# A change to a kernel

A Trainium2 kernel in raw Bass. Each change is traced through the code before it is run; then its result is given, and at the end why.

## The inputs

The reference program's inputs, by name, type and shape:

~~~text
L0_attn_x: float32 [16, 512, 128]
L0_attn_Wq: float32 [128, 128]
L0_attn_bq: float32 [128]
L0_attn_Wkd: float32 [128, 64]
L0_attn_bkd: float32 [64]
L0_attn_Wku: float32 [32, 256]
L0_attn_bku: float32 [256]
L0_attn_Wo: float32 [128, 128]
L0_attn_bo: float32 [128]
L0_ffn_w_gate: int32 [384, 128]
L0_ffn_w_up: int32 [384, 128]
L0_ffn_w_down: int32 [128, 384]
L1_attn_w_qkv: float32 [128, 384]
L1_attn_w_out: float32 [128, 128]
L1_attn_b_out: float32 [128]
L1_ffn_W_up: float32 [64, 1024]
L1_ffn_A_up: float32 [64, 64, 32]
L1_ffn_B_up: float32 [64, 64, 32]
L1_ffn_scale_up: float32 [1]
L1_ffn_bias_up: float32 [4096]
L1_ffn_W_down: float32 [64, 4096]
L1_ffn_A_down: float32 [64, 32, 64]
L1_ffn_B_down: float32 [64, 32, 64]
L1_ffn_scale_down: float32 [1]
L1_ffn_bias_down: float32 [1024]
~~~

## The kernel

This version passes the check below. Parts that the changes do not touch are left out, as marked.

~~~python
from contextlib import ExitStack
import numpy as np
import concourse.bass as bass
from concourse import mybir
F32 = mybir.dt.float32
BF16 = mybir.dt.bfloat16
I32 = mybir.dt.int32
U32 = mybir.dt.uint32
ALU = mybir.AluOpType
ACT = mybir.ActivationFunctionType
AX = mybir.AxisListType
P = 128
D = 128
RUN = 64
TOK = P * RUN
CH = 4
NCH = RUN // CH
HID = 384
HB = HID // P
EPS = 1e-5
BATCH, SEQ, HEADS, HD = 16, 512, 16, 8
# ... lines 22 to 31 left out
    def sb(self, name, shape, dt=F32):
        return self.stack.enter_context(self.nc.sbuf_tensor(f"{self.name}_{name}", shape, dt))
# ... lines 34 to 44 left out
    def link(ins):
        n[0] += 1
        ins.then_inc(sem, 1)
        eng.wait_ge(sem, n[0])
    return link
def pass_waits(eng, sem):
    eng.sem_inc(sem, 1)
def setup(nc, keep, a):
    with Stage(nc, "setup") as st:
# ... lines 54 to 84 left out
        def _(dve):
            dve.wait_ge(loaded_w, 48)
            for n in ("gate", "up", "down"):
                nc.vector.tensor_scalar(deq[n][:, :, :].rearrange("p h d -> p (h d)"), raw[n][:, :],
                                        1.0 / 127.0, None, ALU.mult).then_inc(dequantized, 1)
# ... lines 90 to 100 left out
def layer_norm_stats(nc, keep, name):
    x, mean, rstd = keep["x"], keep["mean"], keep["rstd"]
    with Stage(nc, name) as st:
# ... lines 104 to 108 left out
        def _(dve):
# ... lines 110 to 124 left out
            nc.vector.tensor_tensor(var[:, :], var[:, :], diff[:, :], ALU.add).then_inc(var_ready, 1)
# ... lines 126 to 134 left out
def ffn(nc, keep, name):
    x, ident = keep["x"], keep["ident"]
    with Stage(nc, name) as st:
# ... lines 138 to 140 left out
        hT = [st.sb(f"hT{k}", [P, HB, CH * P]) for k in range(2)]
        turn_ps, down_ps = st.ps("turn", [P, CH, P]), st.ps("downp", [P, CH, D])
# ... lines 143 to 145 left out
        silu_ready, h_ready, down_ready, added = (st.sem(n) for n in ("silu_ready", "h_ready", "down_ready", "added"))
        block = st.block()
        @block.vector
        def _(dve):
# ... lines 150 to 155 left out
            def hidden(c, k, ring=True):
                if ring:
                    dve.wait_ge(down_ready, c - 1)
                for h in range(HB):
                    dve.wait_ge(silu_ready, c * HB + h + 1)
                    nc.vector.tensor_tensor(hT[k][:, h, :], silu[h][:, :], up_ps[h][:, :], ALU.mult)\
                      .then_inc(h_ready, 1)
            def add(c):
                dve.wait_ge(down_ready, c + 1)
                xs = x[:, bass.ds(c * CH, CH), :]
                nc.vector.scalar_tensor_tensor(out=xs, in0=down_ps[:, :, :], scalar=0.5, in1=xs,
                                               op0=ALU.mult, op1=ALU.add).then_inc(added, 1)
# ... lines 168 to 188 left out
        def _(pe):
# ... lines 190 to 196 left out
            def gate_up(c, k, ring=True):
                pe.wait_ge(xnT_ready, c + 1)
                for h in range(HB):
                    if ring:
                        pe.wait_ge(h_ready, (c - 1) * HB + h + 1)
# ... lines 202 to 204 left out
            def down(c, k, ring=True):
                pe.wait_ge(h_ready, (c + 1) * HB)
# ... lines 207 to 233 left out
        def _(act):
            def copy_turned(c, k, ring=True):
# ... lines 236 to 238 left out
                nc.scalar.copy(xnT[k][:, :], turn_ps[:, :, :].rearrange("p a b -> p (a b)")).then_inc(xnT_ready, 1)
            def gates(c, ring=True):
                for h in range(HB):
                    act.wait_ge(gated, c * HB + h + 1)
                    if ring:
                        act.wait_ge(h_ready, (c - 1) * HB + h + 1)
# ... lines 245 to 267 left out
def mla_project(nc, keep, a, st0, name):
    x, ident = keep["x"], keep["ident"]
    xnT, q_dram, k_dram, v_dram = st0
    with Stage(nc, name + "t") as st:
        xn = [st.sb(f"xn{k}", [P, CH, D]) for k in range(2)]
        turn_ps = [st.ps(f"turn{k}", [P, CH, P]) for k in range(2)]
        xn_ready, turned, copied = (st.sem(n) for n in ("xn_ready", "turned", "copied"))
# ... lines 275 to 290 left out
        def _(pe):
            def turn(c, k, ring=True):
                pe.wait_ge(xn_ready, c + 1)
                if ring:
                    pe.wait_ge(copied, c - 1)
# ... lines 296 to 304 left out
        def _(act):
            with act.Fori(0, NCH // 2) as j:
                for k in range(2):
                    c = 2 * j + k
                    act.wait_ge(turned, c + 1)
                    nc.scalar.copy(xnT_runs[:, :, bass.ds(c * CH, CH)].rearrange("d p t -> d t p"),
                                   turn_ps[k][:, :, :]).then_inc(copied, 1)
            act.wait_ge(copied, NCH)
    with Stage(nc, name + "p") as st:
# ... lines 314 to 320 left out
        part = [[st.sb(f"{n}part{k}", [P, 3, SEQ], BF16) for k in range(2)] for n in "qk"]
# ... lines 322 to 338 left out
        def _(sp):
# ... lines 340 to 347 left out
            def store(b, k, first):
                for n, (dram, order) in enumerate(((q_dram, Q_PART), (k_dram, K_PART))):
                    sp.wait_ge(part3, 2 * b + n + 1)
                    for s in range(SLOTS):
                        sp.dma_start(dram[:, 16 * s:16 * s + 16, bass.ds(b * SEQ, SEQ)],
                                     part[n][k][:, order[s], :]).then_inc(parts_stored[k], 16)
# ... lines 354 to 360 left out
        def _(pool):
# ... lines 362 to 367 left out
            def split(b, k, first):
                for n in range(2):
# ... lines 370 to 372 left out
                    nc.gpsimd.tensor_tensor(rest1[n][k][:, :], whole[n][k][:, :], part[n][k][:, 0, :],
                                            ALU.subtract).then_inc(left1, 1)
                for n in range(2):
                    pool.wait_ge(part2, 2 * b + n + 1)
                    nc.gpsimd.tensor_tensor(rest2[n][k][:, :], rest1[n][k][:, :], part[n][k][:, 1, :],
                                            ALU.subtract).then_inc(left2, 1)
            batches(pool, split)
        @block.scalar
        def _(act):
            def evacuate(b, k, first):
# ... lines 383 to 388 left out
                for n, (ps, mm) in enumerate(((q_ps, q_mm), (k_ps, k_mm))):
# ... lines 390 to 392 left out
                    if n == 0:
                        nc.scalar.activation(whole[n][k][:, :], ps[:, :], ACT.Identity, bias=bq[:, 0:1],
                                             scale=HD ** -0.5).then_inc(whole_ready, 1)
# ... lines 396 to 401 left out
        def _(dve):
            dve.wait_ge(wloaded, 96)
            nc.vector.tensor_scalar(bq[:, :], bq[:, :], HD ** -0.5, None, ALU.mult).then_inc(scaled, 1)
            def work(b, k, first):
# ... lines 406 to 410 left out
                for n in range(2):
# ... lines 412 to 414 left out
                    nc.vector.tensor_copy(part[n][k][:, 0, :], whole[n][k][:, :]).then_inc(part1, 1)
# ... lines 416 to 419 left out
                for n in range(2):
                    dve.wait_ge(left1, 2 * b + n + 1)
                    nc.vector.tensor_copy(part[n][k][:, 1, :], rest1[n][k][:, :]).then_inc(part2, 1)
                for n in range(2):
                    dve.wait_ge(left2, 2 * b + n + 1)
                    nc.vector.tensor_copy(part[n][k][:, 2, :], rest2[n][k][:, :]).then_inc(part3, 1)
# ... lines 426 to 457 left out
def mla_attend(nc, keep, a, st0, name):
    ident, identb = keep["ident"], keep["identb"]
    xnT, q_dram, k_dram, v_dram = st0
    with Stage(nc, name) as st:
# ... lines 462 to 481 left out
        cleared, consts = st.sem("cleared"), st.sem("consts")
# ... lines 483 to 488 left out
        link_sem, mstack_ready, m_turned, m_ready = (st.sem(n) for n in ("link", "mstack_ready", "m_turned", "m_ready"))
# ... lines 490 to 505 left out
        def _(sp):
            sp.wait_ge(cleared, 4)
            def load(i, k):
# ... lines 509 to 520 left out
                if g == 2:
                    if there(i, k - 8):
                        sp.wait_ge(v_ready, 2 * i + par - 1)
                        pass_waits(sp, sp_passed)
# ... lines 525 to 571 left out
        def _(dve):
# ... lines 573 to 589 left out
            def split_max(i, k):
# ... lines 591 to 593 left out
                top, rest, parts = mx[k % 2], mrest[k % 2], mstack[k % 2]
# ... lines 595 to 605 left out
                nc.vector.tensor_copy(parts[:, :, :, 2], rest[:, :, :]).then_inc(mstack_ready, 1)
            def divide(i, k):
# ... lines 608 to 616 left out
                nc.vector.tensor_tensor(
                    out_tok[:, :, g * 32:g * 32 + 32].rearrange("p b (h c) -> p b h c", h=4), raw[:, :, :, 0:HD],
                    recip[:, :, :].unsqueeze(3).broadcast_to([P, NKB, 4, HD]), ALU.mult).then_inc(tok_ready, 1)
            dve.wait_ge(consts, 7)
# ... lines 621 to 626 left out
        def _(pool):
# ... lines 628 to 632 left out
            for k in range(2):
                nc.gpsimd.memset(v_aug[k][:, :, :, :], 0.0).then_inc(consts, 1)
                nc.gpsimd.memset(mstack[k][:, :, :, :], 0.0).then_inc(consts, 1)
            nc.gpsimd.memset(mask_q[:, :], 0.0).then_inc(consts, 1)
            nc.gpsimd.memset(mask_k[:, :], 0.0).then_inc(consts, 1)
            pool.wait_ge(consts, 6)
            nc.gpsimd.affine_select(out=mask_q[:, :], in_=mask_q[:, :], compare_op=ALU.is_ge, fill=NEG, base=0,
                                    pattern=[[-1, P]], channel_multiplier=1).then_inc(consts, 1)
            nc.gpsimd.affine_select(out=mask_k[:, :], in_=mask_k[:, :], compare_op=ALU.is_ge, fill=NEG, base=0,
                                    pattern=[[1, P]], channel_multiplier=-1).then_inc(consts, 1)
            for k in range(2):
                nc.gpsimd.memset(v_aug[k][:, :, :, HD:HD + 1], 1.0).then_inc(consts, 1)
            pool.wait_ge(heads_ready, 1)
            def keys(i, k):
# ... lines 647 to 650 left out
                if there(i, k - 8):
                    pool.wait_ge(score_mm, (s - 7) * NEX)
                    pass_waits(pool, pool_passed)
# ... lines 654 to 658 left out
                if g == 2:
                    pool.wait_ge(v_loaded[par], 16 * (i + 1))
                    if there(i, k - 8):
                        pool.wait_ge(values_mm, 8 * i + 4 * par - 4)
                        pass_waits(pool, pool_passed)
# ... lines 664 to 666 left out
            pool.wait_ge(consts, 10)
            steps(pool, keys)
            pool.wait_ge(bo_loaded, 16)
            nc.gpsimd.tensor_tensor(keep["x"][:, :, :], keep["x"][:, :, :],
                                    bo[:, :].unsqueeze(1).broadcast_to([P, RUN, D]), ALU.add).then_inc(x_biased, 1)
            pool.wait_ge(x_biased, 1)
        @block.tensor
        def _(pe):
            pe.wait_ge(consts, 10)
# ... lines 676 to 784 left out
def mla_output(nc, keep, a, st0, name):
    x, outT = keep["x"], st0[0]
    with Stage(nc, name) as st:
# ... lines 788 to 805 left out
        def _(dve):
            for c in range(NCH):
                dve.wait_ge(projected, c + 1)
                xs = x[:, c * CH:(c + 1) * CH, :]
                nc.vector.tensor_tensor(xs, xs, out_ps[c % 4][:, :, :], ALU.add).then_inc(added, 1)
            dve.wait_ge(added, NCH)
def mla(nc, keep, a, name):
    with ExitStack() as ctx:
        xnT = ctx.enter_context(nc.sbuf_tensor(f"{name}_xnT", [P, TOK], F32))
# ... lines 815 to 821 left out
E = 64
TOKS = 8
NS = RUN // TOKS
UI, UO = 32, 64
TAB = UI * UO
HALF = P // 2
MOE_TABLES = ("A_up", "B_up", "A_down", "B_down")
def moe_tables(nc, keep, a, tab, name):
    ident = keep["ident"]
    with Stage(nc, name) as st:
        raw = [st.sb(f"raw{k}", [P, TAB]) for k in range(2)]
# ... lines 833 to 839 stand in the diff
        zeroed, scaled, consts = st.sem("zeroed"), st.sem("scaled"), st.sem("consts")
        block = st.block()
        @block.sync
        def _(sp):
            sp.dma_start(router_up[:, :, :], a["L1_ffn_W_up"].rearrange("e (t d) -> e t d", t=TOKS)).then_inc(loaded_r, 16)
            for h in range(2):
                sp.dma_start(router_down[:, :, h, :], a["L1_ffn_W_down"].rearrange("e (h o p) -> e h o p", h=2, p=UO)[:, h])\
                  .then_inc(loaded_r, 16)
                sp.dma_start(bias_rows[:, h, :], a["L1_ffn_bias_up"].rearrange("(o p) -> o p", p=UO)).then_inc(loaded_r, 16)
            sp.dma_start(tab["bias_down"][:, :], a["L1_ffn_bias_down"].partition_broadcast(P)).then_inc(loaded_r, 16)
            sp.dma_start(tab["scale_up"][:, :], a["L1_ffn_scale_up"].partition_broadcast(P)).then_inc(loaded_r, 16)
            sp.dma_start(tab["scale_down"][:, :], a["L1_ffn_scale_down"].partition_broadcast(P)).then_inc(loaded_r, 16)
        @block.scalar
        def _(act):
            for n, w in enumerate(MOE_TABLES):
                if n >= 2:
                    act.wait_ge(split_done, n - 1)
                for h in range(2):
                    act.dma_start(raw[n % 2][h * HALF:(h + 1) * HALF, :],
                                  a["L1_ffn_" + w].rearrange("e o i -> e (o i)")).then_inc(loaded[n % 2], 16)
            for n in range(6):
                act.wait_ge(turned, n + 1)
# ... lines 862 to 868 stand in the diff
            act.wait_ge(copied, 6)
        @block.tensor
        def _(pe):
            pe.wait_ge(loaded_r, 8 * 16)
            for t in range(TOKS):
                mm = nc.tensor.transpose(turn_ps[0][:, t, :], router_up[:, t, :], ident[0:E, 0:E])
            mm.then_inc(turned, 1)
            nc.tensor.transpose(turn_ps[1][:, 0, :], bias_rows[:, :, :].rearrange("o h p -> o (h p)"),
                                ident[0:UO, 0:UO]).then_inc(turned, 1)
            for n in range(4):
                pe.wait_ge(copied, n + 1)
                for t in range(TOKS):
                    mm = nc.tensor.transpose(turn_ps[n % 2][:, t, :], router_down[:, n * TOKS + t, :, :].rearrange("e h p -> e (h p)"),
                                             ident[0:E, 0:E])
                mm.then_inc(turned, 1)
        @block.gpsimd
        def _(pool):
            nc.gpsimd.iota(tab["expert_no"][:, :, :], pattern=[[0, 2], [1, E]], base=0, channel_multiplier=0,
                           allow_small_or_imprecise_dtypes=True).then_inc(consts, 1)
            for n in ("spread", "pick_half", "pick0", "pick1"):
                nc.gpsimd.memset(tab[n][:, :], 0.0).then_inc(zeroed, 1)
            nc.gpsimd.memset(tab["euler"][:, :], float(np.e)).then_inc(zeroed, 1)
            pool.wait_ge(zeroed, 5)
            for b in range(2):
                nc.gpsimd.affine_select(out=tab["spread"][:, :], in_=tab["spread"][:, :], compare_op=ALU.not_equal,
                                        fill=1.0, base=-HALF * b, pattern=[[-1, HALF]], channel_multiplier=1)\
                  .then_inc(consts, 1)
                pool.wait_ge(consts, 2 + b)
        @block.vector
        def _(dve):
            link = chained(dve, link_sem)
            dve.wait_ge(zeroed, 5)
            for h in range(2):
                rows = slice(h * HALF, (h + 1) * HALF)
                link(nc.vector.memset(tab["pick_half"][rows, rows], 1.0))
                link(nc.vector.memset(tab["pick0"][rows, h * HALF:h * HALF + 32], 1.0))
                link(nc.vector.memset(tab["pick1"][rows, h * HALF + 32:(h + 1) * HALF], 1.0))
            dve.wait_ge(loaded_r, 8 * 16)
            link(nc.vector.tensor_scalar(tab["bias_down"][:, :], tab["bias_down"][:, :], 0.5, None, ALU.mult))
            link(nc.vector.tensor_scalar(tab["scale_down"][:, :], tab["scale_down"][:, :], 0.5, None, ALU.mult))
            for n, w in enumerate(MOE_TABLES):
                dve.wait_ge(loaded[n % 2], 32 * (n // 2 + 1))
                r, left, mid = raw[n % 2], rest[n % 2], second[n % 2]
                two, third = tab[w], tab[w + "3"]
                link(nc.vector.tensor_copy(two[:, :], r[:, :]))
                link(nc.vector.tensor_tensor(left[:, :], r[:, :], two[:, :], ALU.subtract))
                link(nc.vector.tensor_copy(mid[:, :], left[:, :]))
                link(nc.vector.tensor_copy(two[HALF:P, :], mid[HALF:P, :]))
                link(nc.vector.tensor_tensor(left[0:HALF, :], left[0:HALF, :], mid[0:HALF, :], ALU.subtract))
# ... lines 918 to 923 stand in the diff
        xn = st.sb("xn", [P, TOKS, D])
        xnT = st.sb("xnT", [P, TOKS, P])
        xsT = st.sb("xsT", [P, 32, 2, UI])
        Bu, Au = st.sb("Bu", [P, 32, UO]), st.sb("Au", [P, 32, UO])
        Zu = st.sb("Zu", [P, 32, UO])
        hT = [st.sb(f"hT{k}", [P, 2, 32, UO]) for k in range(2)]
        hR = st.sb("hR", [P, UI, P])
        Bd = st.sb("Bd", [P, 2, 32, 2, 32])
        Ad = st.sb("Ad", [P, 2, 32, 2, 32])
        ytok = xnT[:, :, :].rearrange("p t n -> p (t n)")
        lgT = st.sb("lgT", [P, P])
        lg, top, topi = st.sb("lg", [P, E]), st.sb("top", [P, 8]), st.sb("topi", [P, 8], U32)
        chosen, gap, ratio, den = st.sb("chosen", [P, 2]), st.sb("gap", [P, 1]), st.sb("ratio", [P, 1]), st.sb("den", [P, 1])
        prob = st.sb("prob", [P, 2])
        onehot = [st.sb(f"onehot{k}", [P, 2 * E], BF16) for k in range(2)]
        spreadp = st.sb("spreadp", [P, 2, HALF])
        ohTu = st.sb("ohTu", [P, 2, 2, 2, 32], BF16)
        ohTd = st.sb("ohTd", [P, 2, P], BF16)
        probu, probd = st.sb("probu", [P, HALF]), st.sb("probd", [P, 2, HALF])
        gat_ps = [st.ps(f"gat{k}", [P, 512]) for k in range(2)]
        z_ps = [st.ps(f"z{k}", [P, 8, UO]) for k in range(2)]
        y_ps = st.ps("y", [P, 32, 32])
# ... lines 946 to 952 stand in the diff
        y_flat = y_ps[:, :, :].rearrange("p a b -> p (a b)")
        h_ps = [y_flat[:, b * 512:(b + 1) * 512].rearrange("p (n o) -> p n o", n=8) for b in range(2)]
        def turns(eng, one):
            one(-1, 1)
# ... lines 957 to 964 left out
        def has(s, d):
            return not isinstance(s, int) or 0 <= s + d < NS
        def before(s, j, up):
            if not isinstance(s, int) or 0 < s < NS:
                return 2 * up * s - up + j
            return j if s == 0 else 2 * up * NS - 2 * up + j
        def uses(s, j):
            if isinstance(s, int) and s == -1:
                return j - 2
            return 5 * s + 1 + j - (3 if isinstance(s, int) and s == NS else 0)
        def routing(s, down):
            if isinstance(s, int) and s == -1:
# ... lines 977 to 981 left out
        def _(pe):
            def gather(s, j):
                if j < 16:
                    m, w, q = j // 8, "BA"[j // 4 % 2], j % 4
                    if j % 4 == 0 and m == 0:
                        pe.wait_ge(S["free0"], uses(s - 1, 4) + 1)
                else:
                    w, m, q = "BA"[(j - 16) // 8], (j - 16) // 4 % 2, j % 4
                    if j == 16:
                        pe.wait_ge(S["free0"], uses(s, 1) + 1)
                n = before(s, j, 16)
                if j >= 2 or not isinstance(s, int) or s > 0:
                    pe.wait_ge(S["gat_read"], n - 1)
                out = gat_ps[j % 2]
                if j < 16:
                    lhs = ohTu[:, m, :, :, :].rearrange("e h k n -> e (h k n)")
                    for c, t in enumerate((w + "_up", w + "_up3")):
                        mm = nc.tensor.matmul(out[:, :], lhs, tab[t][:, q * 512:(q + 1) * 512], start=(c == 0), stop=(c == 1))
                else:
                    k, half = q // 2, q % 2
                    for c, t in enumerate((w + "_down", w + "_down3")):
                        cols = tab[t][:, :].rearrange("e (p b j) -> e p b j", b=2, j=32)
                        for h in range(2):
                            for b in range(2):
                                n0 = 64 * h + 32 * m
                                mm = nc.tensor.matmul(out[64 * h + 32 * b:64 * h + 32 * b + 32, :],
                                                      ohTd[:, k, n0:n0 + 32], cols[:, half * 16:half * 16 + 16, b, :],
                                                      start=(c == 0), stop=(c == 1))
                mm.then_inc(S["gat_mm"], 1)
            def z_free(s, j):
                if j % 8 >= 2 or not isinstance(s, int) or s > 0:
                    pe.wait_ge(S["z_read"], before(s, j, 8) - 1)
            def up_right(s, m, u):
                if u == 0:
                    pe.wait_ge(S["gat_read"], before(s, 8 * m + 4, 16))
                    pe.wait_ge(S["xsT_ready"], 8 * s + 4 * m + 4)
                z_free(s, 4 * m + u)
                pass_waits(pe, S["pe_passed"])
# ... lines 1020 to 1024 left out
                mm.then_inc(S["z_mm"], 1)
            def up_left(s, m, u):
                if u == 0:
                    pe.wait_ge(S["gat_read"], before(s, 8 * m + 8, 16))
                    pe.wait_ge(S["z_read"], before(s, 4 * m + 4, 8))
                if m == 0 and u < 2:
# ... lines 1031 to 1043 stand in the diff
                    pe.wait_ge(S["gat_read"], before(s, 20 + 4 * m, 16))
                    pe.wait_ge(S["h_ready"], 8 * s)
                z_free(s, 8 + 4 * m + u)
                pass_waits(pe, S["pe_passed"])
                for n in range(8 * u, 8 * u + 8):
                    for h in range(2):
                        rows = slice(64 * h, 64 * h + 64)
                        mm = nc.tensor.matmul(z_ps[u % 2][rows, n % 8, :], hT[k][rows, m, n, :],
                                              Bd[rows, m, n, :, :].rearrange("p k c -> p (k c)"), start=True, stop=True)
                mm.then_inc(S["z_mm"], 1)
            def down_left(s, u):
                if u == 0:
# ... lines 1056 to 1062 stand in the diff
                        for m in range(2):
                            rows, g = slice(64 * h, 64 * h + 64), 2 * h + m
                            for k in range(2):
                                mm = nc.tensor.matmul(y_ps[32 * g:32 * g + 32, n, :], Ad[rows, m, n, k, :],
                                                      Bd[rows, m, n, k, :], start=(k == 0), stop=(k == 1))
                if u == 7:
                    mm.then_inc(S["y_mm"], 1)
            def router(s, down, t0, t1):
                use, steps = (0, UI) if down else (3, TOKS)
                if t0 == 0:
                    if down:
                        pe.wait_ge(S["hR_ready"], s)
# ... lines 1075 to 1078 left out
                for t in range(t0, t1):
                    half = slice(64 * (t % 2), 64 * (t % 2) + 64)
                    if down:
                        lhs, rhs = tab["router_downT"][:, t, :], hR[:, t, :]
                    else:
                        lhs, rhs = tab["router_upT"][:, t, :], xnT[:, t, :]
                    mm = nc.tensor.matmul(misc[0][half, 0:P], lhs, rhs, start=(t < 2), stop=(t >= (UI if down else TOKS) - 2))
                if t1 == steps:
                    mm.then_inc(S["log_mm"], 1)
            def logits(s, down):
# ... lines 1089 to 1091 left out
                nc.tensor.matmul(misc[1][:, 0:E], lgT[:, :], tab["spread"][:, :], start=True, stop=True).then_inc(S["logits"], 1)
            def choices(s, down):
                pe.wait_ge(S["one_ready"], routing(s, down) + 1)
                pe.wait_ge(S["free0"], uses(s, 1 if down else 4))
                for k in range(2):
                    mm = nc.tensor.transpose(misc[0][:, :].bitcast(BF16)[:, k * P:(k + 1) * P], onehot[k][:, :], identb[:, :])
                mm.then_inc(S["oh_turned"], 1)
                pe.wait_ge(S["probs_ready"], routing(s, down) + 1)
                pe.wait_ge(S["free1"], uses(s, 1 if down else 4))
                if down:
                    mm = nc.tensor.matmul(misc[1][:, 0:P], tab["pick_half"][:, :], spreadp[:, :, :].rearrange("p k c -> p (k c)"),
                                          start=True, stop=True)
                else:
                    for k in range(2):
                        mm = nc.tensor.matmul(misc[1][:, 0:HALF], tab[f"pick{k}"][:, :], spreadp[:, k, :],
                                              start=(k == 0), stop=(k == 1))
                mm.then_inc(S["spread_mm"], 1)
# ... lines 1109 to 1116 left out
            def turn(s, k):
                up, down, nxt = has(s, 0), has(s, -1), has(s, 1)
# ... lines 1119 to 1126 left out
                if up:
                    for u in range(4):
                        up_left(s, 0, u)
                        gather(s, 8 + u)
                    for u in range(4):
                        up_right(s, 1, u)
                        gather(s, 12 + u)
                        if down and u == 1:
                            choices(s, True)
                elif down:
                    choices(s, True)
                if nxt:
                    turn_x(s)
                for u in range(4):
                    if up:
                        up_left(s, 1, u)
                    if down:
                        gather(s, 16 + u)
                if nxt:
                    router(s, False, 0, TOKS)
                for u in range(4):
                    if down:
                        down_right(s, 0, u, 1 - k)
                        gather(s, 20 + u)
                    if nxt and u == 0:
                        logits(s, False)
                for u in range(4):
# ... lines 1154 to 1171 stand in the diff
        @block.vector
        def _(dve):
            def norm(s):
                if not (isinstance(s, int) and s == -1):
                    dve.wait_ge(S["turned_x"], 2 * s + 2)
                    dve.wait_ge(S["xsT_ready"], 8 * s + 8)
                for t in range(TOKS):
                    ins = normalize(nc, keep, xn[:, t, :], s * TOKS + TOKS + t)
                ins.then_inc(S["xn_ready"], 1)
            def square(s, u):
                m, h, k = u // 4, u // 2 % 2, u % 2
                if u == 0:
                    dve.wait_ge(S["xn_ready"], s + 1)
                src, dst = 64 * h + 32 * m, 64 * h + 32 * k
                nc.vector.transpose(xsT[dst:dst + 32, :, k, :].rearrange("j n i -> j i n"),
                                    xn[src:src + 32, :, :].rearrange("n t (c j) -> n (t c) j", j=32))\
                  .then_inc(S["xsT_ready"], 1)
            def placed(s, j):
                dve.wait_ge(S["gat_mm"], before(s, j, 16) + 1)
                src = gat_ps[j % 2][:, :].rearrange("n (c j) -> n c j", j=32)
                if j < 16:
                    q, dst = j % 4, (Bu, Au)[j // 4 % 2]
                    out = dst[:, :, q * 16:q * 16 + 16].rearrange("j n c -> j c n")
                else:
                    t, m, q = (j - 16) // 8, (j - 16) // 4 % 2, j % 4
                    if j % 8 == 0 and not (isinstance(s, int) and s == 1):
                        dve.wait_ge(S["y_mm"], s - 1)
                    dst = (Bd, Ad)[t]
                    out = dst[:, m, :, q // 2, q % 2 * 16:q % 2 * 16 + 16].rearrange("j n c -> j c n")
                nc.vector.transpose(out, src).then_inc(S["gat_read"], 1)
            def weigh_up(s, m, u):
                dve.wait_ge(S["z_mm"], before(s, 4 * m + u, 8) + 1)
                if u == 0 and m == 0:
                    dve.wait_ge(S["free1"], uses(s - 1, 4) + 1)
                c = 32 * m + 8 * u
# ... lines 1207 to 1219 stand in the diff
                    dve.wait_ge(S["free1"], uses(s, 1) + 1)
                c = 32 * m + 8 * u
                nc.vector.tensor_tensor(Bd[:, m, 8 * u:8 * u + 8, :, :],
                                        z_ps[u % 2][:, :, :].rearrange("p n (k c) -> p n k c", k=2),
                                        probd[:, :, c:c + 8].rearrange("p k n -> p n k").unsqueeze(3)
                                        .broadcast_to([P, 8, 2, 32]), ALU.mult).then_inc(S["z_read"], 1)
            def route(s, down, part):
                r = routing(s, down)
                LINKS = 7
                def link(n, ins):
                    ins.then_inc(S["link"], 1)
                def linked(n):
                    dve.wait_ge(S["link"], r * LINKS + n)
                if part == 0:
                    dve.wait_ge(S["logits"], r + 1)
                    nc.vector.tensor_copy(lg[:, :], misc[1][:, 0:E]).then_inc(S["free1"], 1)
                    dve.wait_ge(S["free1"], uses(s, 0 if down else 3) + 1)
                    pass_waits(dve, S["dve_passed"])
                    link(1, nc.vector.max(out=top[:, :], in_=lg[:, :]))
                    linked(1)
                    nc.vector.tensor_tensor(gap[:, :], top[:, 1:2], top[:, 0:1], ALU.subtract).then_inc(S["pow_in"], 1)
                    link(2, nc.vector.max_index(out=topi[:, :], in_max=top[:, :], in_values=lg[:, :]))
                elif part == 1:
                    linked(2)
                    link(3, nc.vector.tensor_copy(chosen[:, :], topi[:, 0:2]))
                    dve.wait_ge(S["pow_done"], r + 1)
                    link(4, nc.vector.tensor_scalar(den[:, :], ratio[:, :], 1.0, None, ALU.add))
                elif part == 2:
                    if not (isinstance(s, int) and s == -1):
                        dve.wait_ge(S["oh_turned"], r)
                    linked(4)
                    for k in range(2):
                        ins = nc.vector.tensor_scalar(onehot[k][:, :], tab["expert_no"][:, :, :].rearrange("p a e -> p (a e)"),
                                                      chosen[:, k:k + 1], None, ALU.is_equal)
                    ins.then_inc(S["one_ready"], 1)
                    link(5, nc.vector.reciprocal(prob[:, 0:1], den[:, :]))
                else:
                    if not (isinstance(s, int) and s == -1):
# ... lines 1258 to 1266 stand in the diff
                nc.vector.transpose(ytok.rearrange("n (o p) -> n p o", p=32),
                                    y_ps[:, :, :].rearrange("o n p -> o p n")).then_inc(S["y_read"], 1)
            def add(s):
# ... lines 1270 to 1277 stand in the diff
                    if up:
                        weigh_up(s, 0, u)
                        placed(s, 4 + u)
                    if ended and u == 1:
                        turn_back(s - 1)
                    if ended and u == 3:
# ... lines 1284 to 1290 stand in the diff
                    if up:
                        square(s, 4 + u)
                if nxt:
                    norm(s)
                if up:
# ... lines 1296 to 1325 stand in the diff
            turns(dve, turn)
            turn_back(NS)
            add(NS)
            dve.wait_ge(S["x_done"], NS)
        @block.gpsimd
        def _(pool):
            def turn(s, k):
                if has(s, 0):
                    pool.wait_ge(S["xn_ready"], s + 1)
                    xs = x[:, bass.ds(s * TOKS, TOKS), :].rearrange("p t d -> p (t d)")
                    nc.gpsimd.tensor_tensor(xs, xs, tab["bias_down"][:, :], ALU.add).then_inc(S["x_biased"], 1)
                for down in (True, False):
                    if has(s, -1 if down else 1):
                        r = routing(s, down)
                        pool.wait_ge(S["pow_in"], r + 1)
                        nc.gpsimd.tensor_tensor(ratio[:, :], tab["euler"][:, :], gap[:, :], ALU.pow).then_inc(S["pow_done"], 1)
            turns(pool, turn)
        @block.scalar
        def _(act):
            def copy_logits(s, down):
                act.wait_ge(S["log_mm"], routing(s, down) + 1)
                if not (isinstance(s, int) and s == -1):
                    act.wait_ge(S["logits"], routing(s, down))
                nc.scalar.copy(lgT[:, :], misc[0][:, 0:P]).then_inc(S["free0"], 1)
            def copy_choices(s, down):
                r = routing(s, down)
                act.wait_ge(S["oh_turned"], r + 1)
                turned = misc[0][:, :].bitcast(BF16)[:, 0:2 * P]
                if down:
                    nc.scalar.copy(ohTd[:, :, :], turned.rearrange("e (k n) -> e k n", k=2)).then_inc(S["free0"], 1)
                else:
                    if has(s, 0):
                        act.wait_ge(S["gat_mm"], before(s, 16, 16))
                    for k in range(2):
                        ins = nc.scalar.copy(ohTu[:, :, :, k, :].rearrange("e m h n -> e h m n"),
                                             turned[:, k * P:(k + 1) * P].rearrange("e (h m n) -> e h m n", h=2, m=2))
                    ins.then_inc(S["free0"], 1)
                act.wait_ge(S["spread_mm"], r + 1)
                if down:
                    nc.scalar.copy(probd[:, :, :], misc[1][:, 0:P].rearrange("p (k c) -> p k c", k=2)).then_inc(S["free1"], 1)
                else:
                    if has(s, 0):
# ... lines 1368 to 1376 stand in the diff
                for b in range(2):
                    act.wait_ge(S["turned_x"], 2 * s + 3 + b)
                    nc.scalar.copy(xnT[:, 4 * b:4 * b + 4, :].rearrange("p t n -> p (t n)"), misc[b][:, :])\
                      .then_inc(S[f"free{b}"], 1)
            def for_router(s, k):
                act.wait_ge(S["h_ready"], 8 * s + 8)
                if has(s, -1):
                    act.wait_ge(S["log_mm"], routing(s, True) + 1)
                for h in range(2):
                    for o in range(2):
                        ins = nc.scalar.copy(
                            hR[64 * o:64 * o + 64, :, 64 * h:64 * h + 64],
                            hT[k][64 * h:64 * h + 64, :, :, 32 * o:32 * o + 32].rearrange("p m n o -> p o (m n)"))
                ins.then_inc(S["hR_ready"], 1)
            def turn(s, k):
# ... lines 1392 to 1401 stand in the diff
                    for u in range(4):
                        gelu(s, 1, u, k)
                if nxt:
                    copy_logits(s, False)
                if up:
                    for_router(s, k)
                if nxt:
                    copy_choices(s, False)
            turns(act, turn)
WR = 8
# ... lines 1412 to 1414 left out
def window(nc, keep, a, name):
    x, ident = keep["x"], keep["ident"]
    with Stage(nc, name) as st:
        wqkv, wo = st.sb("wqkv", [P, 3, D]), st.sb("wo", [P, D])
        bias = st.sb("bias", [P, D])
# ... lines 1420 to 1442 left out
        S = {n: st.sem(n) for n in names}
# ... lines 1444 to 1465 left out
        def _(sp):
            sp.dma_start(wqkv[:, :, :].rearrange("p a d -> p (a d)"), a["L1_attn_w_qkv"]).then_inc(S["loaded"], 16)
            sp.dma_start(wo[:, :], a["L1_attn_w_out"]).then_inc(S["loaded"], 16)
            sp.dma_start(bias[:, :], a["L1_attn_b_out"].partition_broadcast(P)).then_inc(S["loaded"], 16)
# ... lines 1470 to 1534 left out
        def _(act):
            def move(c, j, out, src=None, n=None):
                n = fill(c, j) if n is None else n
                act.wait_ge(S["filled"], n + 1)
                nc.scalar.copy(out, bank[(3 + j) % 4][:, :, :] if src is None else src).then_inc(S["moved"], 1)
# ... lines 1540 to 1561 left out
            def attend(c):
                t0, t1 = rows(c)
                lanes = slice(t0 * HEADS, t1 * HEADS)
                for w in range(2):
                    act.wait_ge(S["dif_ready"], 2 * c + w + 1)
                    nc.scalar.activation(pr[:, w, :, lanes], pr[:, w, :, lanes], ACT.Exp, scale=WSCALE).then_inc(S["exp_done"], 1)
# ... lines 1568 to 1613 left out
        def _(dve):
            def edges():
                for n, at in enumerate((0, 7)):
                    nc.vector.tensor_reduce(inner[n][:, :], ident[:, at:P:8], AX.X, ALU.add).then_inc(S["masks"], 1)
                    dve.wait_ge(S["masks"], 3 * n + 1)
                    nc.vector.tensor_scalar(count[n][:, :], inner[n][:, :], -1.0, 2.0, ALU.mult, ALU.add).then_inc(S["masks"], 1)
                    nc.vector.tensor_scalar(inner[n][:, :], inner[n][:, :], -1.0, 1.0, ALU.mult, ALU.add).then_inc(S["masks"], 1)
# ... lines 1621 to 1639 left out
                def link(v, ins):
                    ins.then_inc(S["link"], 1)
                    dve.wait_ge(S["link"], link_value(c, v))
# ... lines 1643 to 1679 left out
            def add_bias(c):
                t0, t1 = rows(c)
                parts = [(t0, t1, 2.0)]
                if first(c):
                    parts = [(2, 4, count[0][:, 0:1]), (4, WR, 2.0)]
                if last(c):
                    parts = [(0, 2, count[1][:, 0:1])]
                for s0, s1, times in parts:
                    xs = x[:, bass.ds(c * WR - 2 + s0, s1 - s0), :]
# ... lines 1689 to 1691 left out
            def add(c):
# ... lines 1693 to 1695 left out
                xs = x[:, bass.ds(c * WR - 2 + t0, t1 - t0), :]
                nc.vector.tensor_tensor(xs, xs, out_ps[:, t0:t1, :], ALU.add).then_inc(S["added"], 1)
# ... lines 1698 to 1724 left out
def macaron(nc, a, out, stages=range(6)):
# ... lines 1726 to 1728 left out
    with ExitStack() as ctx:
# ... lines 1730 to 1732 left out
        with ExitStack() as first:
# ... lines 1734 to 1740 left out
                layer_norm_stats(nc, keep, "ln1")
                mla(nc, keep, a, "mla")
            if 2 in stages:
                layer_norm_stats(nc, keep, "ln2")
# ... lines 1745 to 1751 stand in the diff
        if 3 in stages or 5 in stages:
            moe_tables(nc, keep, a, tab, "tables")
        if 3 in stages:
            layer_norm_stats(nc, keep, "ln3")
            moe(nc, keep, tab, "moe0")
# ... lines 1757 to 1759 left out
        if 5 in stages:
            layer_norm_stats(nc, keep, "ln5")
            moe(nc, keep, tab, "moe1")
# ... lines 1763 to 1781 left out
~~~

## The check

Each version is built for the chip and then run in the instruction-level simulator with its race detector on. The run must end, and the outputs must be finite and agree with the reference within bounds. A version can fail by a data race, a semaphore race, a deadlock, NaN or inf, wrong values, a read of memory that it has not written, or a refusal by the build. The simulator fills memory that was never written with NaN and refuses most reads of bytes that still belong to an earlier tile. The race detector takes semaphore waits and drains, with what follows from them, as order. Queue order serves between TensorE's matmuls and transposes, except in the row-tile case below; on another engine it does not order a compute instruction's write after an earlier compute instruction's read, whatever the distance. It also counts as data races, when nothing orders them, two engines on one PSUM bank and 32-partition quadrant, reads included; two matmuls from different row tiles of one tiling mode into one bank and quadrant; and two Pool instructions in which different Q7 cores both read or both write the same 16 partitions, the cores being counted from each operand's start partition. A wait on an engine's compute instruction covers its earlier compute instructions. Most reads of SBUF or PSUM bytes last written under another tensor's name are refused, padding included.

## Change 1, to the kernel above

~~~diff
--- before.py
+++ after.py
@@ -833,7 +833,7 @@
         rest = [st.sb(f"rest{k}", [P, TAB]) for k in range(2)]
         second = [st.sb(f"second{k}", [P, TAB], BF16) for k in range(2)]
         router_up, router_down = st.sb("router_up", [E, TOKS, P]), st.sb("router_down", [E, UI, 2, UO])
-        bias_rows = st.sb("bias_rows", [UO, 2, UO])
+        bias_rows, bias_left = st.sb("bias_rows", [UO, 2, UO]), st.sb("bias_left", [P, 2, UO])
         turn_ps = [st.ps(f"turn{k}", [P, TOKS, E]) for k in range(2)]
         loaded, loaded_r = [st.sem(f"loaded{k}") for k in range(2)], st.sem("loaded_r")
         link_sem, split_done, turned, copied = st.sem("link"), st.sem("split_done"), st.sem("turned"), st.sem("copied")
@@ -862,7 +862,7 @@
                 if n == 0:
                     out, src = tab["router_upT"][:, :, :], turn_ps[0][:, :, :]
                 elif n == 1:
-                    out, src = tab["bias_upT"][:, :], turn_ps[1][:, 0, :]
+                    out, src = bias_left[:, 0, :], turn_ps[1][:, 0, :]
                 else:
                     out, src = tab["router_downT"][:, (n - 2) * TOKS:(n - 1) * TOKS, :], turn_ps[n % 2][:, :, :]
                 nc.scalar.copy(out, src).then_inc(copied, 1)
@@ -918,6 +918,19 @@
                 link(nc.vector.memset(third[HALF:P, :], 0.0))
                 link(nc.vector.tensor_copy(third[0:HALF, :], left[0:HALF, :]))
                 dve.sem_inc(split_done, 1)
+            dve.wait_ge(copied, 2)
+            bias, left = bias_left[:, 0, :], bias_left[:, 1, :]
+            parts = tab["bias_up"]
+            link(nc.vector.tensor_copy(parts[:, 0, :], bias))
+            link(nc.vector.tensor_tensor(left, bias, parts[:, 0, :], ALU.subtract))
+            link(nc.vector.tensor_copy(parts[:, 1, :], left))
+            link(nc.vector.tensor_copy(parts[HALF:P, 0, :], parts[HALF:P, 1, :]))
+            link(nc.vector.tensor_tensor(left, left, parts[:, 1, :], ALU.subtract))
+            link(nc.vector.tensor_copy(parts[0:HALF, 1, :], left[0:HALF]))
+            link(nc.vector.memset(parts[HALF:P, 1, :], 0.0))
+            dve.wait_ge(consts, 3)
+            for h in range(2):
+                link(nc.vector.tensor_copy(tab["both"][:, h * HALF:(h + 1) * HALF], tab["spread"][:, :]))
 def moe(nc, keep, tab, name):
     x, ident, identb = keep["x"], keep["ident"], keep["identb"]
     with Stage(nc, name) as st:
@@ -946,7 +959,7 @@
         misc = [st.ps(f"misc{k}", [P, 512]) for k in range(2)]
         names = ("xn_ready", "turned_x", "log_mm", "logits", "one_ready", "pow_in", "pow_done",
                  "probs_ready", "oh_turned", "spread_mm", "free0", "free1", "gat_mm",
-                 "gat_read", "z_mm", "z_read", "h_mm", "h_raw", "h_ready", "hR_ready", "pe_passed", "dve_passed",
+                 "gat_read", "z_mm", "z_read", "h_mm", "h_ready", "hR_ready", "pe_passed", "dve_passed",
                  "xsT_ready", "y_mm", "y_read", "x_done", "link", "zeroed", "x_biased")
         S = {n: st.sem(n) for n in names}
         block = st.block()
@@ -1031,13 +1044,15 @@
                     if not isinstance(s, int) or s > 1:
                         pe.wait_ge(S["y_read"], s - 1)
                 if 4 * m + u >= 2 or not isinstance(s, int) or s > 0:
-                    pe.wait_ge(S["h_raw"], 8 * s + 4 * m + u - 1)
-                pass_waits(pe, S["pe_passed"])
+                    pe.wait_ge(S["h_ready"], 8 * s + 4 * m + u - 1)
+                for part in range(2):
+                    nc.tensor.matmul(h_ps[u % 2], tab["both"][:, :], tab["bias_up"][:, part, :].unsqueeze(1)
+                                     .broadcast_to([P, 8, UO]), start=(part == 0), stop=False)
                 for n in range(8 * u, 8 * u + 8):
                     for h in range(2):
                         rows = slice(64 * h, 64 * h + 64)
                         mm = nc.tensor.matmul(h_ps[u % 2][rows, n % 8, :], Zu[rows, n, :], Au[rows, n, :],
-                                              start=True, stop=True)
+                                              start=False, stop=(n == 8 * u + 7))
                 mm.then_inc(S["h_mm"], 1)
             def down_right(s, m, u, k):
                 if u == 0:
@@ -1056,7 +1071,7 @@
                     pe.wait_ge(S["gat_read"], before(s, 32, 16))
                     pe.wait_ge(S["z_read"], before(s, 16, 8))
                     if has(s, 0):
-                        pe.wait_ge(S["h_raw"], 8 * s + 8)
+                        pe.wait_ge(S["h_ready"], 8 * s + 8)
                     pass_waits(pe, S["pe_passed"])
                 for n in range(4 * u, 4 * u + 4):
                     for h in range(2):
@@ -1154,18 +1169,18 @@
                     if down:
                         down_right(s, 1, u, 1 - k)
                         gather(s, 24 + u)
-                    if nxt and u == 2:
+                for u in range(4):
+                    if down:
+                        gather(s, 28 + u)
+                    if nxt and u == 1:
                         choices(s, False)
-                if down:
-                    for u in range(4):
-                        gather(s, 28 + u)
                 if up:
                     router(s + 1, True, 0, UI // 2)
                 for u in range(8):
-                    if nxt and u < 4:
-                        gather(s + 1, u)
                     if down:
                         down_left(s, u)
+                    if nxt and u % 2:
+                        gather(s + 1, u // 2)
                     if up:
                         router(s + 1, True, UI // 2 + 2 * u, UI // 2 + 2 * u + 2)
             turns(pe, turn)
@@ -1207,13 +1222,6 @@
                 nc.vector.tensor_tensor(Zu[:, 8 * u:8 * u + 8, :], z_ps[u % 2][:, :, :],
                                         probu[:, c:c + 8].unsqueeze(2).broadcast_to([P, 8, UO]), ALU.mult)\
                   .then_inc(S["z_read"], 1)
-            def bias_up(s, m, u, k):
-                dve.wait_ge(S["h_mm"], 8 * s + 4 * m + u + 1)
-                if m == 0 and u == 0 and (not isinstance(s, int) or s > 1):
-                    dve.wait_ge(S["hR_ready"], s - 1)
-                nc.vector.scalar_tensor_tensor(out=hT[k][:, m, 8 * u:8 * u + 8, :], in0=h_ps[u % 2], scalar=tab["scale_up"][:, 0:1],
-                                               in1=tab["bias_upT"][:, :].unsqueeze(1).broadcast_to([P, 8, UO]),
-                                               op0=ALU.mult, op1=ALU.add).then_inc(S["h_raw"], 1)
             def weigh_down(s, m, u):
                 dve.wait_ge(S["z_mm"], before(s, 8 + 4 * m + u, 8) + 1)
                 if m == 0 and u == 0:
@@ -1258,9 +1266,10 @@
                         dve.wait_ge(S["spread_mm"], r)
                     linked(5)
                     link(6, nc.vector.tensor_tensor(prob[:, 1:2], ratio[:, :], prob[:, 0:1], ALU.mult))
-                    link(7, nc.vector.tensor_scalar(spreadp[:, 0, :], tab["spread"][:, :], prob[:, 0:1], None, ALU.mult))
+                    scale = tab["scale_down" if down else "scale_up"][:, 0:1]
+                    link(7, nc.vector.tensor_scalar(spreadp[:, 0, :], tab["spread"][:, :], prob[:, 0:1], scale, ALU.mult, ALU.mult))
                     linked(7)
-                    nc.vector.tensor_scalar(spreadp[:, 1, :], tab["spread"][:, :], prob[:, 1:2], None, ALU.mult)\
+                    nc.vector.tensor_scalar(spreadp[:, 1, :], tab["spread"][:, :], prob[:, 1:2], scale, ALU.mult, ALU.mult)\
                       .then_inc(S["probs_ready"], 1)
             def turn_back(s):
                 dve.wait_ge(S["y_mm"], s)
@@ -1270,8 +1279,7 @@
                 dve.wait_ge(S["y_read"], s)
                 dve.wait_ge(S["x_biased"], s)
                 xs = x[:, bass.ds(s * TOKS - TOKS, TOKS), :].rearrange("p t d -> p (t d)")
-                nc.vector.scalar_tensor_tensor(out=xs, in0=ytok, scalar=tab["scale_down"][:, 0:1], in1=xs,
-                                               op0=ALU.mult, op1=ALU.add).then_inc(S["x_done"], 1)
+                nc.vector.tensor_tensor(xs, xs, ytok, ALU.add).then_inc(S["x_done"], 1)
             def turn(s, k):
                 up, down, nxt, ended = has(s, 0), has(s, -1), has(s, 1), has(s, -2)
                 for u in range(4):
@@ -1284,7 +1292,6 @@
                         add(s - 1)
                 for u in range(4):
                     if up:
-                        bias_up(s, 0, u, k)
                         placed(s, 8 + u)
                     if down:
                         route(s, True, u)
@@ -1296,30 +1303,26 @@
                     for u in range(4):
                         weigh_up(s, 1, u)
                         placed(s, 12 + u)
-                for u in range(4):
-                    if up:
-                        bias_up(s, 1, u, k)
-                    if down:
+                if down:
+                    for u in range(4):
                         placed(s, 16 + u)
-                for u in range(4):
-                    if down:
+                    for u in range(4):
                         weigh_down(s, 0, u)
                         placed(s, 20 + u)
-                    if nxt:
-                        square(s + 1, u)
-                        if u >= 2:
-                            route(s, False, u - 2)
                 for u in range(4):
                     if down:
                         weigh_down(s, 1, u)
                         placed(s, 24 + u)
-                    if nxt and u < 2:
-                        route(s, False, u + 2)
-                if down:
-                    for u in range(4):
+                    if nxt and u > 0:
+                        route(s, False, u - 1)
+                for u in range(4):
+                    if down:
                         placed(s, 28 + u)
+                    if nxt and u == 0:
+                        route(s, False, 3)
                 if nxt:
                     for u in range(4):
+                        square(s + 1, u)
                         placed(s + 1, u)
             nc.vector.memset(xsT[:, :, :, :], 0.0).then_inc(S["zeroed"], 1)
             dve.wait_ge(S["zeroed"], 1)
@@ -1368,9 +1371,10 @@
                         act.wait_ge(S["z_read"], before(s, 8, 8))
                     nc.scalar.copy(probu[:, :], misc[1][:, 0:HALF]).then_inc(S["free1"], 1)
             def gelu(s, m, u, k):
-                act.wait_ge(S["h_raw"], 8 * s + 4 * m + u + 1)
-                hs = hT[k][:, m, 8 * u:8 * u + 8, :]
-                nc.scalar.activation(hs, hs, ACT.Gelu).then_inc(S["h_ready"], 1)
+                if m == 0 and u == 0 and (not isinstance(s, int) or s > 1):
+                    act.wait_ge(S["hR_ready"], s - 1)
+                act.wait_ge(S["h_mm"], 8 * s + 4 * m + u + 1)
+                nc.scalar.activation(hT[k][:, m, 8 * u:8 * u + 8, :], h_ps[u % 2], ACT.Gelu).then_inc(S["h_ready"], 1)
             def copy_turned(s):
                 if has(s, -2):
                     act.wait_ge(S["x_done"], s - 1)
@@ -1392,10 +1396,11 @@
                 up, down, nxt = has(s, 0), has(s, -1), has(s, 1)
                 if down:
                     copy_logits(s, True)
-                    copy_choices(s, True)
                 if up:
                     for u in range(4):
                         gelu(s, 0, u, k)
+                if down:
+                    copy_choices(s, True)
                 if nxt:
                     copy_turned(s)
                 if up:
@@ -1745,7 +1750,8 @@
                 ffn(nc, keep, "ffn1")
         tab = allocate(ctx, {
             **{w: ([P, TAB], BF16) for w in MOE_TABLES}, **{w + "3": ([P, TAB], BF16) for w in MOE_TABLES},
-            "router_upT": ([P, TOKS, E], F32), "router_downT": ([P, UI, E], F32), "bias_upT": ([P, UO], F32),
+            "router_upT": ([P, TOKS, E], F32), "router_downT": ([P, UI, E], F32), "bias_up": ([P, 2, UO], BF16),
+            "both": ([P, P], BF16),
             "bias_down": ([P, TOKS * D], F32), "scale_up": ([P, 1], F32), "scale_down": ([P, 1], F32),
             "expert_no": ([P, 2, E], F32), "spread": ([P, HALF], F32), "pick_half": ([P, P], F32),
             "pick0": ([P, P], F32), "pick1": ([P, P], F32), "euler": ([P, 1], F32)})
~~~

### Trace

1. The diff, hunk by hunk.
 - moe_tables adds `bias_left` [P, 2, UO] F32. The ACT copy for n==1 now goes there.
 - The DVE tail of moe_tables builds `tab["bias_up"]` and `tab["both"]` in bf16. It waits on `copied` 2 and `consts` 3.
 - moe drops semaphore `h_raw`.
 - `up_left` waits on `h_ready`, loses `pass_waits`, issues two bias matmuls first and accumulates onto them.
 - `down_left` waits on `h_ready`.
 - The PE order moves `choices(s, False)` into the gather 28+u loop, and gather(s+1) to odd u of the last loop.
 - `bias_up` leaves DVE.
 - `spreadp` takes a second scalar, and `add` becomes a plain sum.
 - The DVE order moves `square(s+1)` and `route(s, False)`.
 - `gelu` reads `h_ps` and takes the `hR_ready` wait. ACT runs `copy_choices(s, True)` after gelu(0).
 - The table shapes change.

2. Bias table values. `bias_rows[:, h, :]` holds the same bias for h=0 and 1, so after the transpose partition 64h+p, column o holds bias[64o+p]. The DVE lines give parts0 = hi and left = bias-hi, then parts1 = mid. Rows 64.. of parts0 become mid, left becomes left-mid, rows 0..63 of parts1 become the third piece, and rows 64.. of parts1 become 0. `both[p, 64h+c]` is `spread[p,c]`, which is 1 where p%64==c. Column 64h+c therefore sums rows c and 64+c: hi+mid from part 0, third+0 from part 1. That is the full bias on both halves.

3. Table order. Each DVE step is linked. `copied` 2 means ACT has finished n=0 and n=1, so `bias_left[:, 0, :]` is written on all 128 partitions. `left` is written before it is read. `consts` reaches 3 from one iota and two affine_selects, all Pool, so `spread` is final. Could DVE waiting on `copied` close a cycle? ACT's copies come after its weight DMAs, which need `split_done` up to 2. DVE issues those increments before the new wait, so there is no cycle. The two-input ops start in partition 0 on both operands.

4. Scales. Old: gelu(scale·h + bias). New: the scale enters `probu` through `spreadp`, then `Zu`, and h is linear in `Zu`, so h = scale·old + bias. Down: `probd` scales `Bd` by `scale_down`, already halved in moe_tables, and `y` is linear in `Bd`; `add` needs no scale. The tensor_scalar takes two [P,1] pointers, both F32; the Trainium skill's Vector page requires only that they share a dtype. Values agree.

5. PSUM in `up_left`. `h_ps[b]` is 512 fp32 columns, one bank. The first bias matmul has start=True over 128 partitions, so it clears the bits of the bank in all four quadrants and then sets all 512 columns. The second adds, as do the 16 small ones with start=False. As the PSUM page of the Trainium skill states, a matmul without first_mm adds where the bit is set, and it always is here. `stop` at the last n only has no effect on silicon. The moving operand [P, 8, UO] with a broadcast step matches the output shape. Each matmul pairs bf16 with bf16 or F32 with F32.

6. Row tiles. The bias matmul takes the whole 128-row array; the small ones use 64-row tiles h=0 and 1. Is that a row-tile conflict? h=0 writes partitions 0..63 and h=1 writes 64..127, so the two 64-row tiles never share a quadrant. The bias matmul belongs to another tiling mode and overlaps both row ranges. The check names tiles of one mode. This leaves some residual doubt: no printed line shows how the exception for queue order treats mixed modes.

7. `h_ps` reuse. up_left waits `h_ready >= 8s+4m+u-1`. For s=3, m=0, u=0 that is 23, i.e. gelu indexes up to 22. Index 22 is (s=2, m=1, u=2), the last gelu to read bank 0. For u=2, 25 means gelu(3,0,0). `y_read` s-1 guards u<2 at m=0. `down_left` waits 8s+8, all gelus of the turn, before writing the same banks as y. DVE no longer reads h, so ACT is the only reader, ordered both ways by `h_mm` and `h_ready`.

8. `hT` reuse. gelu(s) writes hT[k], last filled in s-2. for_router(s-2) raises `hR_ready` to s-1, which is awaited. down_right in turn s-1 read hT[k] on PE before up_left(s,0,0), whose `h_mm` gelu awaits. Both readers are covered. s=0 and 1 are first uses.

9. `pass_waits` removed. It is an increment on `pe_passed`, which no printed line awaits. The preceding waits still stand in PE's program order before the first bias matmul. Nothing printed depends on it there.

10. Deadlock, middle turn s, first half. PE up_left(s,0,2) needs gelu(s,0,0). ACT runs copy_logits(True), whose `log_mm` came from the end of turn s-1, then gelu, so it is reachable. DVE runs placed(8+u) with route(True, u); parts 2 and 3 await earlier choices only. The logits(True) call lies in the left-out lines. PE choices(True), after up_right(s,1,1), needs one_ready and probs_ready, both issued by DVE before its weigh_up(s,1). It also needs `free0` uses(s,1), which is copy_logits(True). ACT's copy_choices(True) now follows gelu(s,0,3), whose up_left precedes choices on PE. No cycle.

11. Second half. up_left(s,1,2) needs gelu(s,1,0), behind copy_choices(True) and copy_turned(s). These need choices(True) and turn_x, both earlier on PE, and `x_done` s-1, from DVE's first loop. gather(18) needs placed(16), and DVE reaches it after weigh_up(s,1). logits(s,False), after gather(20), needs ACT's copy_logits(False), behind gelu(s,1,3), whose up_left is done. DVE route(False,0..2) runs beside placed(25..27) and needs these logits and Pool. choices(s,False), after gather(29), needs route part 3, which DVE runs after placed(28); gather(28) is already issued. gather(30) needs placed(28). All close.

12. Tail of the turn. router(s+1,True) needs `hR_ready` s+1 from for_router(s), which precedes copy_choices(False) on ACT and needs only past `log_mm` and gelus. gather(s+1,0) needs `free0` uses(s,4)+1, from copy_choices(False). DVE then does square(s+1,u), placed(s+1,u) in the same j order. `free0` and `free1` keep the order logits, choices, turned, logits, choices, so the counts in `uses` still hold. s=-1 and s=NS only drop branches from these lists.

13. `square(s+1)` moved. It reads xn after `xn_ready` s+2 and overwrites xsT, last read by up_right(s,1). weigh_up(s,1,3) on DVE has already awaited that `z_mm`. The next norm awaits `xsT_ready` 8s+8 for its own turn. `probd` and `ohTd` are overwritten only after PE's choices, which waits on DVE's later route. Closed.

14. Space. moe: 122880 for the large tensors plus 3676 small = 126556 B. tab: 32768+2048+8192+256+256+4096+8+512+256+1536+4 = 49932. keep as visible, at the natural sizes of its partly unseen tensors: 32768+512+256+256+256 = 34048. The sum is 210536 against about 208 KiB, about 2,300 B spare. Growth is 256 B. Padding of the few [P,1] tiles costs a few hundred bytes. PSUM is 2+2+2+2 banks as before.

15. Weighing. No fault survives. The riskiest new access is the accumulation of 64-row matmuls onto the 128-row bias write. It closes on the start=True bias matmul covering the bank in all quadrants and on the mode-limited row-tile rule. Left doubts are that mixed-mode ordering and the tight space. The forecast is a pass.

Verdict before the run: it passes the check (chance of passing: 80 in 100).

### Result

The version passed the check.

## Why change 1 passed

A near version deadlocked:

~~~text
DeadlockException: Deadlock detected!
simulate(): machine quiescent with 47 timeline(s) still parked — deadlock:
  core 0 I-7932: parked on SemWait { wait: SyncWait { sync_type: semaphore, id: 129, ant_name: Some("tables_split_done"), wait_mode: sem_ge_imm, wait_value: Some(1), wait_reg: None }, receive_overhead_ns: 4 }
  core 0 I-7963: parked on SemWait { wait: SyncWait { sync_type: semaphore, id: 131, ant_name: Some("tables_copied"), wait_mode: sem_ge_imm, wait_value: Some(1), wait_reg: None }, receive_overhead_ns: 29 }
~~~

From that version to this one (the hunks that bear on the fault; 4 others are left out):

~~~diff
--- before.py
+++ after.py
@@ -905,17 +905,4 @@
                 link(nc.vector.memset(tab["pick1"][rows, h * HALF + 32:(h + 1) * HALF], 1.0))
             dve.wait_ge(loaded_r, 8 * 16)
-            dve.wait_ge(copied, 2)
-            bias, left = bias_left[:, 0, :], bias_left[:, 1, :]
-            parts = tab["bias_up"]
-            link(nc.vector.tensor_copy(parts[:, 0, :], bias))
-            link(nc.vector.tensor_tensor(left, bias, parts[:, 0, :], ALU.subtract))
-            link(nc.vector.tensor_copy(parts[:, 1, :], left))
-            link(nc.vector.tensor_copy(parts[HALF:P, 0, :], parts[HALF:P, 1, :]))
-            link(nc.vector.tensor_tensor(left, left, parts[:, 1, :], ALU.subtract))
-            link(nc.vector.tensor_copy(parts[0:HALF, 1, :], left[0:HALF]))
-            link(nc.vector.memset(parts[HALF:P, 1, :], 0.0))
-            dve.wait_ge(consts, 3)
-            for h in range(2):
-                link(nc.vector.tensor_copy(tab["both"][:, h * HALF:(h + 1) * HALF], tab["spread"][:, :]))
             link(nc.vector.tensor_scalar(tab["bias_down"][:, :], tab["bias_down"][:, :], 0.5, None, ALU.mult))
             link(nc.vector.tensor_scalar(tab["scale_down"][:, :], tab["scale_down"][:, :], 0.5, None, ALU.mult))
@@ -932,4 +919,17 @@
                 link(nc.vector.tensor_copy(third[0:HALF, :], left[0:HALF, :]))
                 dve.sem_inc(split_done, 1)
+            dve.wait_ge(copied, 2)
+            bias, left = bias_left[:, 0, :], bias_left[:, 1, :]
+            parts = tab["bias_up"]
+            link(nc.vector.tensor_copy(parts[:, 0, :], bias))
+            link(nc.vector.tensor_tensor(left, bias, parts[:, 0, :], ALU.subtract))
+            link(nc.vector.tensor_copy(parts[:, 1, :], left))
+            link(nc.vector.tensor_copy(parts[HALF:P, 0, :], parts[HALF:P, 1, :]))
+            link(nc.vector.tensor_tensor(left, left, parts[:, 1, :], ALU.subtract))
+            link(nc.vector.tensor_copy(parts[0:HALF, 1, :], left[0:HALF]))
+            link(nc.vector.memset(parts[HALF:P, 1, :], 0.0))
+            dve.wait_ge(consts, 3)
+            for h in range(2):
+                link(nc.vector.tensor_copy(tab["both"][:, h * HALF:(h + 1) * HALF], tab["spread"][:, :]))
 def moe(nc, keep, tab, name):
     x, ident, identb = keep["x"], keep["ident"], keep["identb"]
~~~

The easiest break was the position of `dve.wait_ge(copied, 2)`. ACT makes its copies only after its weight loads, and at n == 2 it stops at `act.wait_ge(split_done, n - 1)`, which needs 1. Only DVE's weight loop raises that semaphore, through `dve.sem_inc(split_done, 1)`. In the passing version the whole loop stands before the new wait. ACT therefore gets `split_done` 1 and 2, issues its loads, runs its copies and raises `copied`.

The near version put the bias block right after `dve.wait_ge(loaded_r, 8 * 16)`, before the loop. DVE then waits for copies that ACT cannot begin until DVE has split a table. The message shows `tables_split_done` at wait value 1, likely ACT at n = 2, and `tables_copied` at wait value 1, likely PE's `pe.wait_ge(copied, n + 1)` at n = 0. DVE's own wait for 2 is not among the two printed lines.

The rule is in the code: engines run their own streams in order, so a wait must not stand ahead of the increment that its producer needs. In the main stage, the full-bank start=True bias matmul makes the later start=False sums defined.

On a chip. No chip run of this version is shown, and a pass in the simulator leaves that open.

The trace in hindsight. The forecast was right. Step 3 decided it: it asked whether DVE's wait on `copied` closes a cycle, and closed it with the `split_done` increments issued before that wait. This is exactly the order that the near version reverses. The recounts agree: `h_ready` 23 covers gelu indexes 0 to 22, and the space sum, with `keep` as visible, is 126556 + 49932 + 34048 = 210536 B, leaving about 2,300 B. Step 14 rests on natural sizes for left-out `keep` tensors and a guessed padding; the build settles that it fits. Step 6 left open how the checker treats a full-row matmul followed by 64-row ones; the pass settles that for the checker only. Step 10 rests on left-out lines for logits(True).

To carry over. When a block with a new wait is added to an engine's stream, trace what the awaited engine must receive first, and check that this engine's own increments towards it are issued before the wait.
